# A change to a kernel

A Trainium2 kernel in Tile for eight cores. Each change is traced through the code before it is run; then its result is given, and at the end why.

## The inputs

From the reference program:

~~~python
kernel_name = 'mk_macaron_d1_jaxref_r8_64c3c9'
_drawn_inputs = setup_float32
def setup_float32(seed: int=0):
    np.random.seed(seed)
    _w = jnp.asarray
    def _L0_attn_setup():
        import jax, jax.numpy as jnp
        import numpy as np
        import math
        DIM = 128
        HEADS = 16
        DIM_K = DIM // HEADS
        SEQ = 256
        def _rope_tables(seq_len, dim):
            pos = jnp.arange(seq_len, dtype=jnp.float32)[:, None]
            freqs = jnp.exp(jnp.arange(0, dim, 2, dtype=jnp.float32) * (-math.log(10000.0) / dim))
            ang = pos * freqs
            return (jnp.cos(ang), jnp.sin(ang))
        def _apply_rope(x, cos, sin):
            even = x[..., ::2]
            odd = x[..., 1::2]
            return jnp.concatenate([even * cos - odd * sin, even * sin + odd * cos], axis=-1)
        key = jax.random.key(0)
        ks = jax.random.split(key, 6)
        B, S, D = (2, SEQ, DIM)
        scale = 1.0 / math.sqrt(D)
        return {'x': jax.random.normal(ks[0], (B, S, D), dtype=jnp.float32), 'wq': jax.random.normal(ks[1], (D, D), dtype=jnp.float32) * scale, 'wk': jax.random.normal(ks[2], (D, D), dtype=jnp.float32) * scale, 'wv': jax.random.normal(ks[3], (D, D), dtype=jnp.float32) * scale, 'wo_w': jax.random.normal(ks[4], (D, D), dtype=jnp.float32) * scale, 'wo_b': jax.random.normal(ks[5], (D,), dtype=jnp.float32) * 0.01}
    _L0_attn_in = _L0_attn_setup()
    def _L0_ffn_setup():
        import jax, jax.numpy as jnp
        import numpy as np
        E = 16
        K = 4
        B, S, H, I = (4, 128, 128, 256)
        key = jax.random.key(0)
        k0, k1, k2, k3 = jax.random.split(key, 4)
        scale = 0.02
        return {'hidden_states': jax.random.normal(k0, (B, S, H), jnp.float32), 'router_w': jax.random.normal(k1, (H, E), jnp.float32) * scale, 'router_b': jnp.zeros((E,), jnp.float32), 'w1': jax.random.normal(k2, (E, H, I), jnp.float32) * scale, 'b1': jnp.zeros((E, I), jnp.float32), 'w2': jax.random.normal(k3, (E, I, H), jnp.float32) * scale, 'b2': jnp.zeros((E, H), jnp.float32)}
    _L0_ffn_in = _L0_ffn_setup()
    _d = {'L0_attn_x': _L0_attn_in['x'], 'L0_attn_wq': _L0_attn_in['wq'], 'L0_attn_wk': _L0_attn_in['wk'], 'L0_attn_wv': _L0_attn_in['wv'], 'L0_attn_wo_w': _L0_attn_in['wo_w'], 'L0_attn_wo_b': _L0_attn_in['wo_b'], 'L0_ffn_router_w': _L0_ffn_in['router_w'], 'L0_ffn_router_b': _L0_ffn_in['router_b'], 'L0_ffn_w1': _L0_ffn_in['w1'], 'L0_ffn_b1': _L0_ffn_in['b1'], 'L0_ffn_w2': _L0_ffn_in['w2'], 'L0_ffn_b2': _L0_ffn_in['b2']}
    _x0 = _d['L0_attn_x']
    _d['L0_attn_x'] = jax.random.normal(jax.random.fold_in(jax.random.key(0), 1), (1, 2048, 128), dtype=_x0.dtype)
    del _x0
    return _d
def setup_float32(seed=0):
    import zlib
    import numpy as np
    out = dict(_drawn_inputs(seed))
    spreads = {'L0_ffn_router_b': (0.0, 0.1), 'L0_ffn_b1': (0.0, 0.8), 'L0_ffn_b2': (0.0, 0.1)}
    factors = {'L0_attn_wo_b': 4.698, 'L0_ffn_w1': 2.998, 'L0_ffn_w2': 2.694}
    for name, (base, spread) in spreads.items():
        noise = np.random.default_rng([zlib.crc32(name.encode()), seed]).standard_normal(out[name].shape)
        drawn = base * np.exp(spread * noise) if base else spread * noise
        out[name] = jnp.asarray(drawn.astype(out[name].dtype))
    for name, factor in factors.items():
        out[name] = (out[name] * factor).astype(out[name].dtype)
    return out
def setup_inputs():
    return {k: jnp.asarray(v).astype(jnp.bfloat16) for k, v in setup_float32(0).items()}
~~~

## The kernel

This version passes the check below.

~~~python
import math
import numpy as np
import concourse.bass as bass
from concourse import mybir
BF = mybir.dt.bfloat16
F32 = mybir.dt.float32
U32 = mybir.dt.uint32
ALU = mybir.AluOpType
ACTF = mybir.ActivationFunctionType
AX = mybir.AxisListType
E, I, H = 16, 256, 128
NH, DK = 16, 8
KC = 128 + NH * 9
LIMIT = 70.0
GROUPS = [list(range(8))]
def input_shard_spec():
    return {"L0_attn_x": (None, ("core_a", "core_b", "hbm"), None)}
def _rope_table():
    pos = np.arange(2048, dtype=np.float32)[:, None]
    freqs = np.exp(np.arange(0, 128, 2, dtype=np.float32) * (-math.log(10000.0) / 128)).astype(np.float32)
    ang = (pos * freqs).astype(np.float32)
    cos, sin = np.cos(ang), np.sin(ang)
    out = np.zeros((8, 128, 2, 256), np.float32)
    for r in range(8):
        for t in range(2):
            rows = r * 256 + 2 * np.arange(128) + t
            for half in range(2):
                out[r, half * 64:(half + 1) * 64, 0, t * 128:(t + 1) * 128] = cos[rows].T
                out[r, half * 64:(half + 1) * 64, 1, t * 128:(t + 1) * 128] = sin[rows].T
    return out.reshape(8, 128, 512)
def _consts():
    ident = np.eye(128, dtype=np.float32)
    mask = np.zeros((128, 4), np.float32)
    mask[np.arange(128), (np.arange(128) // 8) % 4] = 1.0
    iota = np.tile(np.arange(16, dtype=np.uint32), (128, 4)).view(np.float32)
    return np.concatenate([ident, mask, iota], axis=1)
def kernel(tc, ins, outs):
    nc = tc.nc
    ET = mybir.EngineType
    x_in = ins["L0_attn_x"]
    rope_dram = nc.inline_tensor(_rope_table(), name="rope_tab")
    const_dram = nc.inline_tensor(_consts(), name="const_tab")
    from contextlib import ExitStack
    with ExitStack() as ctx:
        P = ctx.enter_context(tc.sbuf_pool(name="persist", bufs=1))
        W = ctx.enter_context(tc.sbuf_pool(name="work", bufs=2))
        HB = ctx.enter_context(tc.sbuf_pool(name="hid", bufs=8))
        SM = ctx.enter_context(tc.sbuf_pool(name="small", bufs=4))
        PB = ctx.enter_context(tc.sbuf_pool(name="probs", bufs=4))
        PSP = ctx.enter_context(tc.psum_pool(name="ps", bufs=1))
        count = [0]
        def bank(b, shape, nm, dt=F32):
            count[0] += 1
            return PSP.tile(shape, dt, name=f"{nm}_{count[0]}", offset=2048 * b)
        x_bf = P.tile([128, 2, H], BF, name="x_bf")
        cst = P.tile([128, 196], F32, name="cst")
        ident = cst[:, 0:128]
        maskj = cst[:, 128:132]
        iota4 = cst[:, 132:196].bitcast(U32).rearrange("p (j e) -> p j e", j=4)
        b1p = P.tile([128, I], BF, name="b1p")
        ind = [P.tile([128, 4, 128], BF, name=f"ind{u}") for u in range(4)]
        warm = P.tile([128, 512], BF, name="warm")
        econ = P.tile([128, 3], F32, name="econ")
        nhalf = P.tile([128, 1], F32, name="nhalf")
        w1 = [P.tile([128, 4, I], BF, name=f"w1_{j}") for j in range(4)]
        w2 = [P.tile([128, 4, I], BF, name=f"w2_{j}") for j in range(4)]
        rw = P.tile([128, E], BF, name="rw")
        rwf = P.tile([128, E], F32, name="rwf")
        identb = P.tile([128, 128], BF, name="identb")
        maskT = P.tile([128, 4, 128], BF, name="maskT")
        rb = P.tile([128, E], BF, name="rb")
        b2r = P.tile([16, H], BF, name="b2r")
        wraw = P.tile([128, 4, 128], BF, name="wraw")
        wob = P.tile([128, H], BF, name="wob")
        rope = P.tile([128, 2, 256], F32, name="rope")
        nc.vector.memset(warm[:], 0.0)
        nc.vector.memset(b1p[:], 0.0)
        nc.gpsimd.memset(nhalf[:], -0.5)
        nc.gpsimd.memset(econ[:], math.e)
        def load_w1(j, eng):
            eng.dma_start(out=w1[j][:], in_=ins["L0_ffn_w1"][4 * j:4 * j + 4, :, :].rearrange("e h i -> h e i"))
        def load_w2(j, eng):
            eng.dma_start(out=w2[j][:], in_=ins["L0_ffn_w2"][4 * j:4 * j + 4, :, :].rearrange("e (p c) h -> p e (c h)", c=2))
        def row(ap, n):
            return ap.rearrange("(o e) -> o e", o=1).broadcast_to([128, n])
        pid = nc.partition_id()
        nc.sync.dma_start(out=x_bf[:], in_=x_in[0, :, :].rearrange("(p t) h -> p t h", t=2))
        nc.scalar.dma_start(out=b1p[0:16, :], in_=ins["L0_ffn_b1"][:, :])
        nc.sync.dma_start(out=cst[:], in_=const_dram[:, :])
        for i, n in enumerate(("wq", "wk", "wv", "wo_w")):
            nc.gpsimd.dma_start(out=wraw[:, i, :], in_=ins["L0_attn_" + n][:, :])
        load_w1(0, nc.sync)
        nc.sync.dma_start(out=rw[:], in_=ins["L0_ffn_router_w"][:, :])
        nc.sync.dma_start(out=rb[:], in_=row(ins["L0_ffn_router_b"][:], E))
        nc.scalar.preload_act_table(ACTF.Gelu)
        load_w1(1, nc.sync)
        load_w1(2, nc.sync)
        load_w2(0, nc.sync)
        nc.sync.dma_start(out=b2r[:], in_=ins["L0_ffn_b2"][:, :])
        load_w1(3, nc.sync)
        load_w2(1, nc.sync)
        load_w2(2, nc.sync)
        load_w2(3, nc.sync)
        nc.vector.tensor_copy(out=identb[:], in_=ident)
        nc.sync.dma_start(out=rope[:].rearrange("p a b -> p (a b)"), in_=rope_dram[bass.ds(pid, 1), :, :].rearrange("o p f -> (o p) f"))
        nc.sync.dma_start(out=wob[:], in_=row(ins["L0_attn_wo_b"][:], H))
        def ind_copy(u):
            nc.scalar.copy(out=ind[u][:], in_=ident[:, 4 * u:4 * u + 4].unsqueeze(2).broadcast_to([128, 4, 128]))
        pool_pid = nc.gpsimd.partition_id()
        pool_slot = [(pool_pid + (i + 1)) % 8 for i in range(7)]
        def warm_up(n, b):
            wps = bank(b, [128, 512], "wps")
            for _ in range(n):
                nc.tensor.matmul(wps[:], lhsT=warm[:, 0:128], rhs=warm[:], start=True, stop=True)
        warm_up(6, 7)
        def ln_stats(src):
            st = SM.tile([128, 6], F32, tag="st", name="st")
            nc.vector.bn_stats(out=st[:], in_=src)
            mv = SM.tile([128, 2], F32, tag="mv", name="mv")
            nc.vector.bn_aggr(out=mv[:], in_=st[:])
            rs = SM.tile([128, 1], F32, tag="rs", name="rs")
            ve = SM.tile([128, 1], F32, tag="ve", name="ve")
            nc.vector.tensor_scalar_add(ve[:], mv[:, 1:2], 1e-5)
            nc.gpsimd.tensor_tensor(out=rs[:], in0=ve[:], in1=nhalf[:], op=ALU.pow)
            return mv, rs
        def ln_apply(src, dst, mv, rs):
            nc.vector.tensor_scalar(out=dst, in0=src, scalar1=mv[:, 0:1], scalar2=rs[:], op0=ALU.subtract, op1=ALU.mult)
        class Moe:
            def __init__(self, t, xs, nm, xT, ps, hps, pos, engs, share=()):
                self.share = share
                self.t, self.xs, self.nm = t, xs, f"{nm}{t}"
                self.ps, self.hps, self.pos = ps, hps, pos
                self.xTf_copy, self.c_copy = engs
                self.hT, self.hp, self.po, self.added, self.pooled = {}, {}, {}, 0, False
                self.xT = xT[:, t * 128:(t + 1) * 128]
                self.acc = [P.tile([128, H], F32, name=f"acc{self.nm}_{k}") for k in range(3)]
            def pre(self):
                mv, rs = ln_stats(self.xs)
                yield
                xn = W.tile([128, H], F32, tag="xn", name="xn")
                ln_apply(self.xs, xn[:], mv, rs)
                yield
                ch = bank(self.ps, [128, 512], "ch")
                pt, pl, pc, pb = ch[:, 0:128], ch[:, 128:144], ch[0:16, 144:272], ch[:, 272:400]
                nc.tensor.transpose(out=pt, in_=xn[:], identity=ident)
                nc.vector.tensor_copy(out=self.xT, in_=pt)
                xTf = W.tile([128, H], F32, tag="xTf", name="xTf")
                self.xTf_copy(out=xTf[:], in_=pt)
                yield
                nc.tensor.matmul(pl, lhsT=xTf[:], rhs=rwf[:], start=True, stop=True)
                lg = SM.tile([128, E], F32, tag="lg", name="lg")
                nc.vector.tensor_tensor(out=lg[:], in0=pl, in1=rb[:], op=ALU.add)
                yield from self.weights(lg[:])
                yield
                nc.tensor.transpose(out=pc, in_=self.cw[:], identity=ident)
                cT = SM.tile([16, 128], BF, tag="cT", name="cT")
                self.c_copy(out=cT[:], in_=pc)
                yield
                nc.tensor.matmul(pb, lhsT=cT[:], rhs=b2r[:], start=True, stop=True)
                pbS = W.tile([128, H], F32, tag="pbS", name="pbS")
                self.c_copy(out=pbS[:], in_=pb)
                self.pool_add(pbS)
                yield
            def weights(self, lg):
                v8 = SM.tile([128, 8], F32, tag="v8", name="v8")
                nc.vector.max(out=v8[:], in_=lg)
                z = SM.tile([128, 3], F32, tag="z", name="z")
                nc.vector.tensor_tensor(out=z[:], in0=v8[:, 1:4], in1=v8[:, 0:1].broadcast_to([128, 3]), op=ALU.subtract)
                ez = P.tile([128, 4], F32, name=f"ez{self.nm}")
                nc.gpsimd.memset(ez[:, 0:1], 1.0)
                nc.gpsimd.tensor_tensor(out=ez[:, 1:4], in0=econ[:], in1=z[:], op=ALU.pow)
                i8 = SM.tile([128, 8], U32, tag="i8", name="i8")
                nc.vector.max_index(out=i8[:], in_max=v8[:], in_values=lg)
                eq = SM.tile([128, 4, E], F32, tag="eq", name="eq")
                nc.vector.tensor_tensor(out=eq[:], in0=iota4, in1=i8[:, 0:4].unsqueeze(2).broadcast_to([128, 4, E]), op=ALU.is_equal)
                yield
                ssum = SM.tile([128, 1], F32, tag="ssum", name="ssum")
                nc.vector.tensor_reduce(out=ssum[:], in_=ez[:], axis=AX.X, op=ALU.add)
                eqw = SM.tile([128, 4, E], F32, tag="eqw", name="eqw")
                nc.vector.tensor_tensor(out=eqw[:], in0=eq[:], in1=ez[:].unsqueeze(2).broadcast_to([128, 4, E]), op=ALU.mult)
                ri = SM.tile([128, 1], F32, tag="ri", name="ri")
                nc.vector.reciprocal(out=ri[:], in_=ssum[:])
                em = SM.tile([128, E], F32, tag="em", name="em")
                nc.vector.tensor_reduce(out=em[:], in_=eqw[:].rearrange("p j e -> p e j"), axis=AX.X, op=ALU.add)
                self.cw = P.tile([128, E], F32, name=f"cw{self.nm}")
                nc.vector.tensor_scalar(out=self.cw[:], in0=em[:], scalar1=ri[:], scalar2=0.5, op0=ALU.mult, op1=ALU.mult)
            def bias(self, u):
                hp = bank(self.hps[u], [128, 2, 4, 128], "hp")
                for c in range(2):
                    nc.tensor.matmul(hp[:, c, :, :], lhsT=b1p[:].rearrange("e (p c) -> e c p", c=2)[:, c, :],
                                     rhs=ind[u][:], start=True, stop=True, skip_group_check=True)
                self.hp[u] = hp
            def l1(self, u):
                if u not in self.hp:
                    self.bias(u)
                hp = self.hp.pop(u)
                for c in range(2):
                    for ee in range(4):
                        wt = w1[u][:, ee, :].rearrange("h (p c) -> h c p", c=2)
                        nc.tensor.matmul(hp[:, c, ee, :], lhsT=wt[:, c, :], rhs=self.xT, start=False, stop=True,
                                         skip_group_check=True)
                hT = HB.tile([128, 2, 4, 128], BF, tag="hT", name="hT")
                nc.scalar.activation(out=hT[:].rearrange("p c e n -> p (c e n)"), in_=hp[:].rearrange("p c e n -> p (c e n)"), func=ACTF.Gelu)
                self.hT[u] = hT
            def l2(self, u):
                hT = self.hT.pop(u)
                po = bank(self.pos[u], [128, 4, H], "po")
                for ee in range(4):
                    for c in range(2):
                        nc.tensor.matmul(po[:, ee, :], lhsT=hT[:, c, ee, :], rhs=w2[u][:, ee, c * 128:(c + 1) * 128],
                                         start=(c == 0), stop=(c == 1))
                self.po[u] = {ee: po[:, ee, :] for ee in range(4)}
            def pool_add(self, what):
                acc = self.acc[2][:]
                nc.gpsimd.tensor_tensor(out=acc, in0=acc if self.pooled else self.xs, in1=what[:], op=ALU.add)
                self.pooled = True
            def by_pool(self, po, cw):
                tmp = W.tile([128, H], F32, tag="tmp", name="tmp")
                nc.scalar.activation(out=tmp[:], in_=po, func=ACTF.Copy, scale=cw)
                self.pool_add(tmp)
            def add(self, u, ees=range(4)):
                po = self.po[u]
                for ee in ees:
                    if ee not in po:
                        continue
                    p, e = po.pop(ee), 4 * u + ee
                    cw = self.cw[:, e:e + 1]
                    if (u, ee) in self.share:
                        self.by_pool(p, cw)
                        continue
                    acc = self.acc[self.added % 2]
                    if self.added < 2:
                        nc.vector.tensor_scalar(out=acc[:], in0=p, scalar1=cw, scalar2=None, op0=ALU.mult)
                    else:
                        nc.vector.scalar_tensor_tensor(out=acc[:], in0=p, scalar=cw, in1=acc[:],
                                                       op0=ALU.mult, op1=ALU.add)
                    self.added += 1
            def merge(self):
                acc = self.acc[self.added % 2]
                nc.vector.tensor_tensor(out=acc[:], in0=acc[:], in1=self.acc[2][:], op=ALU.add)
                self.added += 1
            def add_last(self, u, y, other, send):
                po, (a, b, c) = self.po.pop(u), self.acc
                for ee, acc in ((0, a), (1, b), (2, a), (None, b), (3, a)):
                    if ee == 2:
                        other.final_sum(y[0][:])
                        send(0)
                    if ee is None:
                        nc.vector.tensor_tensor(out=b[:], in0=b[:], in1=c[:], op=ALU.add)
                    else:
                        nc.vector.scalar_tensor_tensor(out=acc[:], in0=po[ee], scalar=self.cw[:, 4 * u + ee:4 * u + ee + 1], in1=acc[:],
                                                       op0=ALU.mult, op1=ALU.add)
                self.final(y[1][:])
            def final(self, dst):
                nc.vector.tensor_tensor(out=dst, in0=self.acc[0][:], in1=self.acc[1][:], op=ALU.add)
        w1c = P.tile([128, E, I], BF, name="w1c")
        rwc = P.tile([128, E], BF, name="rwc")
        rw2 = P.tile([128, E], F32, name="rw2")
        xn2 = [P.tile([128, H], F32, name=f"xn2_{t}") for t in range(2)]
        c_dram = nc.dram_tensor("c_scratch", [E, 128], BF, kind="Internal")
        def fold_biases():
            nc.vector.tensor_tensor(out=rw2[:], in0=rwf[:], in1=rwc[:], op=ALU.subtract)
            nc.vector.tensor_copy(out=rw2[0:1, :], in_=rb[0:1, :])
            yield
            for j in range(4):
                for k in range(2):
                    w = w1[j][:, 2 * k:2 * k + 2, :]
                    nc.vector.tensor_tensor(out=w, in0=w, in1=w1c[:, 4 * j + 2 * k:4 * j + 2 * k + 2, :], op=ALU.subtract)
                nc.sync.dma_start(out=w1[j][0:1, :, :], in_=ins["L0_ffn_b1"][4 * j:4 * j + 4, :].rearrange("(o e) i -> o e i", o=1))
                yield
        class Moe2(Moe):
            def pre(self):
                mv, rs = ln_stats(self.xs)
                yield
                xn = xn2[self.t]
                ln_apply(self.xs[:, 1:H], xn[:, 1:H], mv, rs)
                ch = bank(self.ps, [128, 400], "ch")
                pt, pl, pc, pb = ch[:, 0:128], ch[:, 128:144], ch[0:16, 144:272], ch[:, 272:400]
                nc.tensor.transpose(out=pt, in_=xn[:], identity=ident)
                nc.vector.tensor_copy(out=self.xT, in_=pt)
                xTf = W.tile([128, H], F32, tag="xTf", name="xTf")
                self.xTf_copy(out=xTf[:], in_=pt)
                yield
                nc.tensor.matmul(pl, lhsT=xTf[:], rhs=rw2[:], start=True, stop=True)
                yield from self.weights(pl)
                yield
                nc.tensor.transpose(out=pc, in_=self.cw[:], identity=ident)
                self.cT = P.tile([16, 128], BF, name=f"cT2_{self.t}")
                self.c_copy(out=self.cT[:], in_=pc)
                if self.t == 1:
                    yield
                    nc.tensor.matmul(pb, lhsT=self.cT[:], rhs=b2r[:], start=True, stop=True)
                    pbS = W.tile([128, H], F32, tag="pbS", name="pbS")
                    act(out=pbS[:], in_=pb)
                    self.pool_add(pbS)
                else:
                    nc.sync.dma_start(out=c_dram[:, :], in_=self.cT[:])
                    self.cB = P.tile([128, E, 128], BF, name="cB")
                    nc.sync.dma_start(out=self.cB[:], in_=c_dram[:, :].rearrange("(o e) n -> o e n", o=1).broadcast_to([128, E, 128]))
                    yield
            def l1(self, u):
                hp = bank(self.hps[u], [128, 2, 4, 128], "hp")
                for c in range(2):
                    for ee in range(4):
                        wt = w1[u][:, ee, :].rearrange("h (p c) -> h c p", c=2)
                        nc.tensor.matmul(hp[:, c, ee, :], lhsT=wt[:, c, :], rhs=self.xT, start=True, stop=True)
                hT = HB.tile([128, 2, 4, 128], BF, tag="hT", name="hT")
                nc.scalar.activation(out=hT[:].rearrange("p c e n -> p (c e n)"), in_=hp[:].rearrange("p c e n -> p (c e n)"), func=ACTF.Gelu)
                self.hT[u] = hT
            def scale(self, u, eng, parts=range(2)):
                for i in parts:
                    h = self.hT[u][:, i, :, :]
                    eng.tensor_tensor(out=h, in0=h, in1=self.cB[:, 4 * u:4 * u + 4, :], op=ALU.mult)
            def l2_sum(self, u, first=False, last=False, chunks=(0, 1)):
                if first:
                    self.sum = bank(self.pos[0], [128, H], "posum")
                    nc.tensor.matmul(self.sum[:], lhsT=self.cT[:], rhs=b2r[:], start=True, stop=False)
                hT = self.hT[u]
                for c in chunks:
                    for ee in range(4):
                        nc.tensor.matmul(self.sum[:], lhsT=hT[:, c, ee, :], rhs=w2[u][:, ee, c * 128:(c + 1) * 128],
                                         start=False, stop=(last and c == 1 and ee == 3))
            def final_sum(self, dst):
                nc.vector.tensor_tensor(out=dst, in0=self.sum[:], in1=self.xs, op=ALU.add)
            def l2(self, u, shared=False):
                ees = [ee for ee in range(4) if ((u, ee) in self.share) == shared]
                po = bank((self.shared_bank if shared else self.pos)[u], [128, len(ees), H], "po")
                for i, ee in enumerate(ees):
                    for c in range(2):
                        nc.tensor.matmul(po[:, i, :], lhsT=self.hT[u][:, c, ee, :], rhs=w2[u][:, ee, c * 128:(c + 1) * 128],
                                         start=(c == 0), stop=(c == 1))
                    self.po.setdefault(u, {})[ee] = po[:, i, :]
            def add_shared(self, u):
                for ee in range(4):
                    if (u, ee) in self.share:
                        self.by_pool(self.po[u].pop(ee), self.cw[:, 4 * u + ee:4 * u + ee + 1])
        def step(g, n=1):
            for _ in range(n):
                next(g, None)
        wT = P.tile([128, 6, 128], BF, name="wT")
        def prep_weights(b):
            pw = bank(b, [128, 4, 128], "pw", BF)
            for i in range(4):
                nc.tensor.transpose(out=pw[:, i, :], in_=wraw[:, i, :], identity=identb[:])
            yield
            for i in (1, 0):
                if i == 0:
                    nc.vector.tensor_copy(out=wT[:, 4:6, :], in_=pw[:, 2:4, :])
                    yield
                pt = pw[:, i, :].rearrange("p (e two) -> p two e", two=2)
                copy = (act, dve)[i]
                copy(out=wT[:, 2 * i, :].rearrange("p (two e) -> p two e", two=2), in_=pt)
                if i:
                    nc.vector.tensor_scalar(out=wT[:, 2 * i + 1, 0:64], in0=pt[:, 1, :], scalar1=-1.0, scalar2=None, op0=ALU.mult)
                else:
                    nc.scalar.mul(wT[:, 2 * i + 1, 0:64], pt[:, 1, :], -1.0)
                copy(out=wT[:, 2 * i + 1, 64:128], in_=pt[:, 0, :])
            yield
        x1 = [P.tile([128, H], F32, name=f"x1_{t}") for t in range(2)]
        kv_own = [P.tile([128, KC + 2 * t], BF, name=f"kv_own{t}") for t in range(2)]
        kv_rem = [P.tile([128, 8, KC + 2 * t], BF, name=f"kv_rem{t}") for t in range(2)]
        qmax = P.tile([NH, 1], F32, name="qmax")
        kv_ord = [[P.tile([128, KC], BF, name=f"kv_ord{t}_{i}") for i in range(7)] for t in range(2)]
        qm = [P.tile([128, 4, 128], BF, name=f"qm{t}") for t in range(2)]
        def heads(ap, d):
            return ap.rearrange("p (h d) -> p h d", h=NH)
        qTs = []
        hm = P.tile([128, NH], BF, name="hm")
        with nc.allow_low_precision("0 and 1"):
            nc.vector.tensor_reduce(out=hm[:], in_=heads(ident, 8), axis=AX.X, op=ALU.add)
        def norms(tiles, b, dst):
            sq = W.tile([128, 2, 128], BF, tag="sq", name="sq")
            for i in range(2):
                nc.vector.tensor_tensor(out=sq[:, i, :], in0=tiles[i][:, 0:128], in1=tiles[i][:, 0:128], op=ALU.mult)
            yield
            ps = bank(b, [NH, 256], "norms")
            nc.tensor.matmul(ps[:], lhsT=hm[:], rhs=sq[:].rearrange("p a b -> p (a b)"), start=True, stop=True)
            nc.vector.tensor_reduce(out=dst, in_=ps[:], axis=AX.X, op=ALU.max)
        def qkv(t, cc, qb):
            mv, rs = ln_stats(x1[t][:])
            yield
            xn = W.tile([128, H], BF, tag="xnb", name="xnb")
            ln_apply(x1[t][:], xn[:], mv, rs)
            pt = bank(qb[0], [128, 128], "qkvt", BF)[:]
            nc.tensor.transpose(out=pt, in_=xn[:], identity=identb[:])
            xT2 = W.tile([128, H], BF, tag="xT2", name="xT2")
            nc.vector.tensor_copy(out=xT2[:], in_=pt)
            yield
            pk = bank(qb[0], [128, 3, 128], "kps")
            for ab in range(2):
                nc.tensor.matmul(pk[:, ab, :], lhsT=wT[:, 2 + ab, :], rhs=xT2[:], start=True, stop=True)
            def q_mm():
                pq = bank(qb[1], [128, 2, 128], "qps")
                for ab in range(2):
                    nc.tensor.matmul(pq[:, ab, :], lhsT=wT[:, ab, :], rhs=xT2[:], start=True, stop=True)
                return pq
            if qb[1] != qb[0]:
                pq = q_mm()
            nc.tensor.matmul(pk[:, 2, :], lhsT=xT2[:], rhs=wT[:, 4, :], start=True, stop=True)
            t1 = W.tile([128, 2, 128], F32, tag="t1", name="t1")
            nc.vector.tensor_tensor(out=t1[:], in0=pk[:, 0:2, :], in1=rope[:, :, t * 128:(t + 1) * 128], op=ALU.mult)
            nc.vector.tensor_tensor(out=kv_own[t][:, 0:128], in0=t1[:, 0, :], in1=t1[:, 1, :], op=ALU.add)
            (act, dve)[t](out=heads(kv_own[t][:, 128:KC], 9)[:, :, 0:8], in_=heads(pk[:, 2, :], 8))
            if t == 1:
                yield from norms([kv_own[0], kv_own[1]], qb[0], kv_own[1][0:NH, KC:KC + 1])
            recv = cc.sems[t]
            inc = cc.remote_dma_broadcast_einops(kv_rem[t][:], kv_own[t][:], remote_sem=recv, repeat="R p f -> S p R f")
            cc.wait_inc(recv, inc, acquire=[kv_rem[t][:]])
            if qb[1] == qb[0]:
                yield
                pq = q_mm()
            t2 = W.tile([128, 2, 128], F32, tag="t2", name="t2")
            nc.vector.tensor_tensor(out=t2[:], in0=pq[:], in1=rope[:, :, t * 128:(t + 1) * 128], op=ALU.mult)
            qT = W.tile([128, 128], BF, tag="qT", name="qT")
            nc.vector.tensor_tensor(out=qT[:], in0=t2[:, 0, :], in1=t2[:, 1, :], op=ALU.add)
            nc.vector.tensor_tensor(out=qm[t][:], in0=qT[:].unsqueeze(1).broadcast_to([128, 4, 128]), in1=maskT[:], op=ALU.mult)
            qTs.append(qT)
            if t == 1:
                yield from norms(qTs, qb[0], qmax[:])
            yield
        def reorder(t):
            for i in range(7):
                nc.gpsimd.tensor_copy(out=kv_ord[t][i][:], in_=kv_rem[t][:, bass.ds(pool_slot[i], 1), 0:KC].rearrange("p o f -> p (o f)"))
        scale = 1.0 / math.sqrt(DK)
        att = [P.tile([128, H], BF, name=f"att{t}") for t in range(2)]
        x2 = [P.tile([128, H], F32, name=f"x2_{t}") for t in range(2)]
        xw = [P.tile([128, H], F32, name=f"xw_{t}") for t in range(2)]
        class Attn:
            groups, lag = [], []
            sizes = [2, 2] + 40 * [3] + [2, 2]
            turn = 0
            def __init__(self, qt):
                self.qt = qt
                self.pv = bank(3 + qt, [128, NH, 9], "pv")
                self.n = 0
            def feed(self, src):
                for g in range(4):
                    Attn.groups.append((self, src, g, self.n == 0, self.n == 63))
                    self.n += 1
                while Attn.turn < len(Attn.sizes) and len(Attn.groups) >= Attn.sizes[Attn.turn]:
                    Attn.score_tile()
            @staticmethod
            def score_tile():
                n = Attn.sizes[Attn.turn]
                now, Attn.groups = Attn.groups[:n], Attn.groups[n:]
                sc = bank((0, 5)[Attn.turn % 2], [128, n, 4, 128], "sc")
                Attn.turn += 1
                for i, (at, src, g, _, _) in enumerate(now):
                    rows = slice(32 * g, 32 * g + 32)
                    nc.tensor.matmul(sc[:, i, :, :], lhsT=src[rows, 0:128], rhs=qm[at.qt][rows, :, :], start=True, stop=True)
                pr = PB.tile([128, 12, 128], BF, tag="pr", name="pr")
                nc.scalar.activation(out=pr[:, 0:4 * n, :], in_=sc[:].rearrange("p a b c -> p (a b) c"), func=ACTF.Exp, scale=scale)
                def pv():
                    for i, (at, src, g, first, last) in enumerate(now):
                        for hh in range(4):
                            nc.tensor.matmul(at.pv[:, 4 * g + hh, :], lhsT=pr[:, 4 * i + hh, :], rhs=heads(src[:, 128:KC], 9)[:, 4 * g + hh, :],
                                             start=(first and hh == 0), stop=(last and hh == 3), skip_group_check=True)
                Attn.lag.append(pv)
                if len(Attn.lag) > 2:
                    Attn.lag.pop(0)()
            @staticmethod
            def drain():
                while Attn.lag:
                    Attn.lag.pop(0)()
        FB = ctx.enter_context(tc.sbuf_pool(name="fallback", bufs=1))
        def safe_heads():
            kmax = FB.tile([NH, 1], F32, name="kmax")
            nc.vector.tensor_reduce(out=kmax[:], in_=kv_rem[1][0:NH, :, KC:KC + 1], axis=AX.XY, op=ALU.max)
            ok = FB.tile([NH, 1], F32, name="ok")
            nc.vector.tensor_scalar(out=ok[:], in0=kmax[:], scalar1=qmax[:], scalar2=(LIMIT / scale) ** 2, op0=ALU.mult, op1=ALU.is_lt)
            ones = FB.tile([NH, 128], F32, name="ones")
            nc.vector.memset(ones[:], 1.0)
            ps = bank(4, [128, 1], "safe")
            yield
            nc.tensor.matmul(ps[:], lhsT=ones[:], rhs=ok[:], start=True, stop=True)
            safe = FB.tile([128, 1], mybir.dt.int32, name="safe")
            nc.vector.tensor_copy(out=safe[:], in_=ps[:])
            nc.vector.tensor_scalar(out=unsafe[:], in0=ps[:], scalar1=NH - 0.5, scalar2=None, op0=ALU.is_lt)
            yield
            yield nc.values_load(safe[0:1, 0:1], engines=(ET.DVE, ET.Pool, ET.SP), min_val=0, max_val=NH, skip_runtime_bounds_check_because="a count of heads")
        unsafe = FB.tile([128, 1], U32, name="unsafe")
        att_max = [FB.tile([128, H], BF, name=f"att_max{t}") for t in range(2)]
        q_dram = nc.dram_tensor("q_scratch", [2, 128, 128], BF, kind="Internal")
        k_dram = nc.dram_tensor("k_scratch", [128, 16, 128], BF, kind="Internal")
        w_dram = nc.dram_tensor("w_scratch", [128, 128], BF, kind="Internal")
        wo1 = P.tile([128, 128], BF, name="wo1")
        v_dram = nc.dram_tensor("v_scratch", [128, 16, 128], BF, kind="Internal")
        def fallback(srcs):
            dma = nc.sync.dma_start
            qn = []
            with nc.allow_non_contiguous_dma("a transpose through DRAM"):
                for t in range(2):
                    dma(out=q_dram[t, :, :], in_=qTs[t][:])
                    qb = FB.tile([128, 128], BF, name=f"fqb{t}")
                    dma(out=qb[:], in_=q_dram[t, :, :].rearrange("d q -> q d"))
                    qn.append(FB.tile([128, 128], F32, name=f"fq{t}"))
                    nc.vector.tensor_copy(out=qn[t][:], in_=qb[:])
                for i, src in enumerate(srcs):
                    dma(out=k_dram[:, i, :], in_=src[:, 0:128])
                    vc = FB.tile([128, 128], BF, tag="fvc", name="fvc")
                    nc.vector.tensor_copy(out=heads(vc[:], 8), in_=heads(src[:, 128:KC], 9)[:, :, 0:8])
                    dma(out=v_dram[:, i, :].rearrange("d k -> k d"), in_=vc[:])
            for h in range(NH):
                def row_bc(dram, d, out):
                    dma(out=out, in_=dram[8 * h + d:8 * h + d + 1, :, :].rearrange("o i k -> o (i k)").broadcast_to([128, 2048]))
                k_bc = FB.tile([128, 8, 2048], BF, tag="fbck", name="fbck")
                for d in range(8):
                    row_bc(k_dram, d, k_bc[:, d, :])
                for t in range(2):
                    sc = FB.tile([128, 2048], F32, tag="fsc", name="fsc")
                    for d in range(8):
                        q = qn[t][:, 8 * h + d:8 * h + d + 1]
                        if d == 0:
                            nc.vector.tensor_scalar(out=sc[:], in0=k_bc[:, d, :], scalar1=q, scalar2=None, op0=ALU.mult)
                        else:
                            nc.vector.scalar_tensor_tensor(out=sc[:], in0=k_bc[:, d, :], scalar=q, in1=sc[:], op0=ALU.mult, op1=ALU.add)
                    mx = FB.tile([128, 1], F32, tag="fmx", name="fmx")
                    nc.vector.tensor_reduce(out=mx[:], in_=sc[:], axis=AX.X, op=ALU.max)
                    nc.vector.tensor_scalar(out=sc[:], in0=sc[:], scalar1=mx[:], scalar2=scale, op0=ALU.subtract, op1=ALU.mult)
                    pr = sc
                    nc.gpsimd.tensor_tensor(out=pr[:], in0=econ[:, 0:1].broadcast_to([128, 2048]), in1=sc[:], op=ALU.pow)
                    o = FB.tile([128, 10], F32, tag="fo", name="fo")
                    nc.vector.tensor_reduce(out=o[:, 8:9], in_=pr[:], axis=AX.X, op=ALU.add)
                    for d in range(8):
                        v_bc = FB.tile([128, 2048], BF, tag="fbcv", name="fbcv")
                        row_bc(v_dram, d, v_bc[:])
                        w = FB.tile([128, 2048], F32, tag="fw", name="fw")
                        nc.vector.tensor_tensor(out=w[:], in0=pr[:], in1=v_bc[:], op=ALU.mult)
                        nc.vector.tensor_reduce(out=o[:, d:d + 1], in_=w[:], axis=AX.X, op=ALU.add)
                    nc.vector.reciprocal(out=o[:, 9:10], in_=o[:, 8:9])
                    nc.vector.tensor_scalar(out=att_max[t][:, 8 * h:8 * h + 8], in0=o[:, 0:8], scalar1=o[:, 9:10], scalar2=None, op0=ALU.mult)
            dma(out=w_dram[:, :], in_=wT[:, 5, :])
            bc = FB.tile([128, 128, 128], BF, tag="fbck", name="fbcw")
            dma(out=bc[:].rearrange("p a b -> p (a b)"), in_=w_dram[:, :].rearrange("(o d) e -> o (d e)", o=1).broadcast_to([128, 128 * 128]))
            am = FB.tile([128, H], F32, name="fam")
            nc.vector.tensor_copy(out=am[:], in_=att_max[1][:])
            for d in range(128):
                nc.vector.scalar_tensor_tensor(out=xw[1][:], in0=bc[:, d, :], scalar=am[:, d:d + 1], in1=xw[1][:], op0=ALU.mult, op1=ALU.add)
            nc.vector.memset(wo1[:], 0.0)
            nc.vector.memset(qm[1][:], 0.0)
        def post(qt, at):
            pv = at.pv
            rc = SM.tile([128, NH], F32, tag="rc", name="rc")
            nc.vector.reciprocal(out=rc[:], in_=pv[:, :, 8])
            nc.vector.tensor_tensor(out=heads(att[qt][:], 8), in0=pv[:, :, 0:8], in1=rc[:].unsqueeze(2).broadcast_to([128, NH, DK]), op=ALU.mult)
            if qt == 0:
                nc.vector.copy_predicated(out=att[0][:], mask=unsafe[:].broadcast_to([128, H]), data=att_max[0][:])
            yield
            ps = bank(3 + qt, [128, 512], "wops")
            pt, po = ps[:, 0:64].bitcast(BF), ps[:, 64:192]
            nc.tensor.transpose(out=pt, in_=att[qt][:], identity=identb[:])
            aT = W.tile([128, H], BF, tag="aT", name="aT")
            nc.vector.tensor_copy(out=aT[:], in_=pt)
            yield
            nc.tensor.matmul(po, lhsT=aT[:], rhs=(wT[:, 5, :], wo1[:])[qt], start=True, stop=True)
            nc.vector.tensor_tensor(out=x2[qt][:], in0=po, in1=xw[qt][:], op=ALU.add)
            yield
        ctx.enter_context(tc.manual_schedule(engines={ET.PE, ET.Activation, ET.Pool, ET.SP}))
        act, dve, pcopy = nc.scalar.copy, nc.vector.tensor_copy, nc.gpsimd.tensor_copy
        xT = P.tile([128, 256], BF, name="xT_a")
        mA = Moe(0, x_bf[:, 0, :], "a", xT, 6, (0, 2, 4, 0), (2, 7, 2, 6), (act, act), share=((0, 3), (1, 3), (2, 3)))
        mB = Moe(1, x_bf[:, 1, :], "a", xT, 3, (4, 0, 4, 0), (7, 2, 4, 3), (act, dve))
        gA, gB, pw = mA.pre(), mB.pre(), prep_weights(7)
        with tc.manual_schedule(engines={ET.DVE}):
            ind_copy(0)
            step(gA)
            step(gB)
            ind_copy(1)
            nc.scalar.copy(out=rwf[:], in_=rw[:])
            for u in (2, 3):
                pcopy(out=ind[u][:], in_=ident[:, 4 * u:4 * u + 4].unsqueeze(2).broadcast_to([128, 4, 128]))
            mA.bias(0)
            step(gA)
            step(gB)
            step(gA)
            step(pw)
            mA.l1(0)
            mA.bias(1)
            step(gA)
            mA.l1(1)
            step(pw)
            mA.l1(2)
            step(gA)
            pcopy(out=maskT[:], in_=maskj.unsqueeze(2).broadcast_to([128, 4, 128]))
            for t in range(2):
                nc.gpsimd.memset(kv_own[t][:, 128:], 1.0)
            for t in range(2):
                nc.gpsimd.memset(att_max[t][:], 0.0)
            for t in range(2):
                nc.gpsimd.memset(xn2[t][:, 0:1], 1.0)
            step(pw)
            mA.bias(3)
            mA.l2(0)
            mA.l1(3)
            step(gA)
            mA.add(0)
            mA.l2(1)
            step(gB)
            step(gA)
            mA.add(1)
            mA.l2(2)
            mA.add(2)
            mA.l2(3)
            mB.l1(0)
            mA.add(3)
            mA.merge()
            mA.final(x1[0][:])
            with tc.collective(replica_groups=GROUPS, shared_outs=[kv_rem[0][:], kv_rem[1][:]], sems=2) as cc:
                qA, qB = qkv(0, cc, (6, 5)), qkv(1, cc, (4, 4))
                mB.l1(1)
                step(qA)
                step(gB)
                mB.l1(2)
                step(qA)
                mB.l2(0)
                step(gB)
                step(qA)
                mB.l1(3)
                mB.l2(1)
                mB.l2(2)
                a0 = Attn(0)
                a0.feed(kv_own[0])
                step(gB)
                step(gB)
                mB.l2(3)
                for u in (0, 1, 3, 2):
                    mB.add(u)
                mB.merge()
                reorder(0)
                mB.final(x1[1][:])
                for i in range(7):
                    a0.feed(kv_ord[0][i])
                    step(qB)
                reorder(1)
        nc.gpsimd.tensor_copy(out=wo1[:], in_=wT[:, 5, :])
        nc.gpsimd.memset(w1c[:, 0, 0:1], 0.0)
        nc.sync.dma_start(out=w1c[:], in_=ins["L0_ffn_w1"][:, 0, :].rearrange("(o e) i -> o e i", o=1).broadcast_to([128, E, I]))
        nc.sync.dma_start(out=rwc[:], in_=ins["L0_ffn_router_w"][0:1, :].broadcast_to([128, E]))
        for t in range(2):
            nc.gpsimd.tensor_tensor(out=xw[t][:], in0=x1[t][:], in1=wob[:], op=ALU.add)
        srcs = [kv_own[0], kv_own[1]] + [kv_ord[t][i] for t in range(2) for i in range(7)]
        a0.feed(kv_own[1])
        for i in range(7):
            a0.feed(kv_ord[1][i])
            if i == 1:
                checks = safe_heads()
                step(checks)
            if i == 2:
                step(checks)
            if i == 3:
                safe = next(checks)
            if i == 4:
                with tc.If(safe < NH):
                    fallback(srcs)
        a1 = Attn(1)
        fold = fold_biases()
        xT = P.tile([128, 256], BF, name="xT_b")
        mA = Moe2(0, x2[0][:], "b", xT, 3, (2, 0, 5, 2), (7,), (dve, dve))
        mB = Moe2(1, x2[1][:], "b", xT, 4, (0, 2, 5, 0), (3, 2, 5, 0), (dve, act), share=((1, 2), (1, 3), (2, 3)))
        mB.shared_bank = (None, 6, 3)
        def rest(m, t, at):
            yield from post(t, at)
            for n, _ in enumerate(m.pre()):
                yield
        rA, rB = rest(mA, 0, a0), rest(mB, 1, a1)
        for i, src in enumerate(srcs):
            a1.feed(src)
            if i >= 1:
                step(rA)
            if i in (3, 5, 7, 9, 11):
                step(fold)
        for _ in rA:
            pass
        mA.l1(0)
        Attn.drain()
        y = [P.tile([128, H], BF, name=f"y{t}") for t in range(2)]
        yall = P.tile([128, 8, 2, H], BF, name="yall")
        ctx.enter_context(tc.manual_schedule(engines={ET.DVE}))
        with tc.collective(replica_groups=GROUPS, shared_outs=[yall[:]], sems=2) as cc:
            def send(t):
                inc = cc.remote_dma_broadcast_einops(yall[:, :, t, :], y[t][:], remote_sem=cc.sems[t], repeat="R p f -> S p R f")
                cc.wait_inc(cc.sems[t], inc, acquire=[yall[:, :, t, :]])
            pool, vec = nc.gpsimd, nc.vector
            step(rB)
            mA.l1(1)
            step(rB)
            warm_up(1, 7)
            step(rB)
            mA.l1(2)
            mA.scale(0, pool, (0,))
            step(rB)
            mA.scale(0, vec, (1,))
            mA.scale(1, vec, (0,))
            mA.l1(3)
            mA.l2_sum(0, first=True, chunks=(0,))
            step(rB)
            mA.l2_sum(0, chunks=(1,))
            mA.scale(2, pool, (0,))
            mA.scale(1, vec, (1,))
            mA.scale(2, vec, (1,))
            mB.l1(0)
            step(rB)
            mA.scale(3, vec)
            mB.l1(1)
            mB.l1(2)
            mA.l2_sum(1)
            mB.l1(3)
            step(rB)
            mB.l2(0)
            mB.add(0)
            mB.l2(1)
            step(rB)
            mB.l2(1, shared=True)
            mB.add_shared(1)
            mB.l2(2)
            mA.l2_sum(2)
            mB.l2(3)
            mB.l2(2, shared=True)
            mB.add_shared(2)
            step(rB)
            mB.add(1)
            mB.add(2)
            mA.l2_sum(3, last=True)
            mB.add_last(3, y, mA, send)
            send(1)
        nc.sync.dma_start(out=outs[0][0, :, :].rearrange("(r p t) h -> p r (t h)", r=8, t=2), in_=yall[:].rearrange("p r t h -> p r (t h)"))
~~~

## The check

Each version is built for the chip and then run in the instruction-level simulator with its race detector on. The run must end, and the outputs must be finite and agree with the reference within bounds. A version can fail by a data race, a semaphore race, a deadlock, NaN or inf, wrong values, a read of memory that it has not written, or a refusal by the build. The simulator fills memory that was never written with NaN and refuses most reads of bytes that still belong to an earlier tile. Tile gives a tile its slot at its first write; tiles of one tag take their slots in the order in which the code first writes them, while other ready work may be reordered; a deadlock over slots is found when the kernel is built.

## Change 1, to the kernel above

~~~diff
--- before.py
+++ after.py
@@ -106,8 +106,6 @@
         nc.sync.dma_start(out=wob[:], in_=row(ins["L0_attn_wo_b"][:], H))
         def ind_copy(u):
             nc.scalar.copy(out=ind[u][:], in_=ident[:, 4 * u:4 * u + 4].unsqueeze(2).broadcast_to([128, 4, 128]))
-        pool_pid = nc.gpsimd.partition_id()
-        pool_slot = [(pool_pid + (i + 1)) % 8 for i in range(7)]
         def warm_up(n, b):
             wps = bank(b, [128, 512], "wps")
             for _ in range(n):
@@ -126,7 +124,9 @@
         def ln_apply(src, dst, mv, rs):
             nc.vector.tensor_scalar(out=dst, in0=src, scalar1=mv[:, 0:1], scalar2=rs[:], op0=ALU.subtract, op1=ALU.mult)
         class Moe:
-            def __init__(self, t, xs, nm, xT, ps, hps, pos, engs, share=()):
+            def __init__(self, t, xs, nm, xT, ps, hps, pos, engs, share=(), host=None):
+                self.host = host
+                self.fine = host is not None
                 self.share = share
                 self.t, self.xs, self.nm = t, xs, f"{nm}{t}"
                 self.ps, self.hps, self.pos = ps, hps, pos
@@ -140,13 +140,19 @@
                 xn = W.tile([128, H], F32, tag="xn", name="xn")
                 ln_apply(self.xs, xn[:], mv, rs)
                 yield
-                ch = bank(self.ps, [128, 512], "ch")
-                pt, pl, pc, pb = ch[:, 0:128], ch[:, 128:144], ch[0:16, 144:272], ch[:, 272:400]
+                if self.host is None:
+                    ch = self.ch = bank(self.ps, [128, 512], "ch")
+                    pt = ch[:, 0:128]
+                else:
+                    pt = self.host.ch[:, 272:400]
                 nc.tensor.transpose(out=pt, in_=xn[:], identity=ident)
                 nc.vector.tensor_copy(out=self.xT, in_=pt)
                 xTf = W.tile([128, H], F32, tag="xTf", name="xTf")
                 self.xTf_copy(out=xTf[:], in_=pt)
                 yield
+                if self.host is not None:
+                    ch = bank(self.ps, [128, 512], "ch")
+                pl, pc, pb = ch[:, 128:144], ch[0:16, 144:272], ch[:, 272:400]
                 nc.tensor.matmul(pl, lhsT=xTf[:], rhs=rwf[:], start=True, stop=True)
                 lg = SM.tile([128, E], F32, tag="lg", name="lg")
                 nc.vector.tensor_tensor(out=lg[:], in0=pl, in1=rb[:], op=ALU.add)
@@ -159,6 +165,7 @@
                 nc.tensor.matmul(pb, lhsT=cT[:], rhs=b2r[:], start=True, stop=True)
                 pbS = W.tile([128, H], F32, tag="pbS", name="pbS")
                 self.c_copy(out=pbS[:], in_=pb)
+                yield
                 self.pool_add(pbS)
                 yield
             def weights(self, lg):
@@ -176,12 +183,18 @@
                 yield
                 ssum = SM.tile([128, 1], F32, tag="ssum", name="ssum")
                 nc.vector.tensor_reduce(out=ssum[:], in_=ez[:], axis=AX.X, op=ALU.add)
+                if self.fine:
+                    yield
                 eqw = SM.tile([128, 4, E], F32, tag="eqw", name="eqw")
                 nc.vector.tensor_tensor(out=eqw[:], in0=eq[:], in1=ez[:].unsqueeze(2).broadcast_to([128, 4, E]), op=ALU.mult)
+                if self.fine:
+                    yield
                 ri = SM.tile([128, 1], F32, tag="ri", name="ri")
                 nc.vector.reciprocal(out=ri[:], in_=ssum[:])
                 em = SM.tile([128, E], F32, tag="em", name="em")
                 nc.vector.tensor_reduce(out=em[:], in_=eqw[:].rearrange("p j e -> p e j"), axis=AX.X, op=ALU.add)
+                if self.fine:
+                    yield
                 self.cw = P.tile([128, E], F32, name=f"cw{self.nm}")
                 nc.vector.tensor_scalar(out=self.cw[:], in0=em[:], scalar1=ri[:], scalar2=0.5, op0=ALU.mult, op1=ALU.mult)
             def bias(self, u):
@@ -399,6 +412,8 @@
             nc.tensor.matmul(pk[:, 2, :], lhsT=xT2[:], rhs=wT[:, 4, :], start=True, stop=True)
             t1 = W.tile([128, 2, 128], F32, tag="t1", name="t1")
             nc.vector.tensor_tensor(out=t1[:], in0=pk[:, 0:2, :], in1=rope[:, :, t * 128:(t + 1) * 128], op=ALU.mult)
+            if t == 0:
+                yield
             nc.vector.tensor_tensor(out=kv_own[t][:, 0:128], in0=t1[:, 0, :], in1=t1[:, 1, :], op=ALU.add)
             (act, dve)[t](out=heads(kv_own[t][:, 128:KC], 9)[:, :, 0:8], in_=heads(pk[:, 2, :], 8))
             if t == 1:
@@ -411,8 +426,12 @@
                 pq = q_mm()
             t2 = W.tile([128, 2, 128], F32, tag="t2", name="t2")
             nc.vector.tensor_tensor(out=t2[:], in0=pq[:], in1=rope[:, :, t * 128:(t + 1) * 128], op=ALU.mult)
+            if t == 0:
+                yield
             qT = W.tile([128, 128], BF, tag="qT", name="qT")
             nc.vector.tensor_tensor(out=qT[:], in0=t2[:, 0, :], in1=t2[:, 1, :], op=ALU.add)
+            if t == 0:
+                yield
             nc.vector.tensor_tensor(out=qm[t][:], in0=qT[:].unsqueeze(1).broadcast_to([128, 4, 128]), in1=maskT[:], op=ALU.mult)
             qTs.append(qT)
             if t == 1:
@@ -558,8 +577,8 @@
         ctx.enter_context(tc.manual_schedule(engines={ET.PE, ET.Activation, ET.Pool, ET.SP}))
         act, dve, pcopy = nc.scalar.copy, nc.vector.tensor_copy, nc.gpsimd.tensor_copy
         xT = P.tile([128, 256], BF, name="xT_a")
-        mA = Moe(0, x_bf[:, 0, :], "a", xT, 6, (0, 2, 4, 0), (2, 7, 2, 6), (act, act), share=((0, 3), (1, 3), (2, 3)))
-        mB = Moe(1, x_bf[:, 1, :], "a", xT, 3, (4, 0, 4, 0), (7, 2, 4, 3), (act, dve))
+        mA = Moe(0, x_bf[:, 0, :], "a", xT, 6, (0, 2, 4, 0), (2, 7, 3, 4), (act, act), share=[(1, ee) for ee in range(4)])
+        mB = Moe(1, x_bf[:, 1, :], "a", xT, 6, (0, 2, 0, 2), (7, 2, 3, 4), (act, dve), host=mA)
         gA, gB, pw = mA.pre(), mB.pre(), prep_weights(7)
         with tc.manual_schedule(engines={ET.DVE}):
             ind_copy(0)
@@ -573,60 +592,70 @@
             step(gA)
             step(gB)
             step(gA)
-            step(pw)
             mA.l1(0)
             mA.bias(1)
             step(gA)
             mA.l1(1)
             step(pw)
+            step(pw)
+            step(gB)
             mA.l1(2)
+            step(pw)
             step(gA)
             pcopy(out=maskT[:], in_=maskj.unsqueeze(2).broadcast_to([128, 4, 128]))
             for t in range(2):
                 nc.gpsimd.memset(kv_own[t][:, 128:], 1.0)
-            for t in range(2):
-                nc.gpsimd.memset(att_max[t][:], 0.0)
-            for t in range(2):
-                nc.gpsimd.memset(xn2[t][:, 0:1], 1.0)
-            step(pw)
+            pool_pid = nc.gpsimd.partition_id()
+            pool_slot = [(pool_pid + (i + 1)) % 8 for i in range(7)]
             mA.bias(3)
             mA.l2(0)
             mA.l1(3)
             step(gA)
             mA.add(0)
-            mA.l2(1)
-            step(gB)
-            step(gA)
-            mA.add(1)
             mA.l2(2)
             mA.add(2)
+            mA.l2(1)
+            mA.add(1)
+            step(gA)
+            step(gA)
             mA.l2(3)
-            mB.l1(0)
             mA.add(3)
             mA.merge()
             mA.final(x1[0][:])
+            mB.l1(0)
             with tc.collective(replica_groups=GROUPS, shared_outs=[kv_rem[0][:], kv_rem[1][:]], sems=2) as cc:
-                qA, qB = qkv(0, cc, (6, 5)), qkv(1, cc, (4, 4))
+                qA, qB = qkv(0, cc, (4, 5)), qkv(1, cc, (4, 4))
                 mB.l1(1)
                 step(qA)
                 step(gB)
                 mB.l1(2)
                 step(qA)
-                mB.l2(0)
+                step(qA)
+                step(gB)
+                step(qA)
+                step(gB)
+                step(qA)
                 step(gB)
                 step(qA)
                 mB.l1(3)
-                mB.l2(1)
-                mB.l2(2)
                 a0 = Attn(0)
                 a0.feed(kv_own[0])
                 step(gB)
+                mB.l2(0)
                 step(gB)
+                step(gB)
+                mB.l2(1)
+                mB.l2(2)
                 mB.l2(3)
-                for u in (0, 1, 3, 2):
+                reorder(0)
+                step(gB)
+                for t in range(2):
+                    nc.gpsimd.memset(att_max[t][:], 0.0)
+                for t in range(2):
+                    nc.gpsimd.memset(xn2[t][:, 0:1], 1.0)
+                for u in range(4):
                     mB.add(u)
                 mB.merge()
-                reorder(0)
                 mB.final(x1[1][:])
                 for i in range(7):
                     a0.feed(kv_ord[0][i])
~~~

### Trace

1. The hunks, in order.
 - `pool_pid`/`pool_slot` leave the setup.
 - `Moe.__init__` gains `host` and `fine`.
 - `Moe.pre`: with a host, the transpose target is `self.host.ch[:, 272:400]`, and the own `ch` bank is taken one segment later.
 - A yield is added between the `pbS` copy and `pool_add`.
 - `weights` gets three yields when `fine`.
 - `qkv` gets three yields for t == 0.
 - `mA`: `ps` 6, `pos` (2, 7, 3, 4), `share` all of u = 1. `mB`: `ps` 3 becomes 6, `hps` (0, 2, 0, 2), `pos` (7, 2, 3, 4), `host=mA`.
 - Driver: the `pw`, `gB`, l2 and add order changes, and the `pool_pid` lines land after the `kv_own` memsets. `qkv(0, cc, (4, 5))` replaces banks (6, 5). The `att_max` and `xn2` memsets and `reorder(0)` move inside the collective.

2. Moved Pool lines. `pool_slot` is read first in `reorder(0)`, which comes after its new place. `att_max` is read by `copy_predicated` in `post` and written in `fallback`, both after the new memsets. `xn2[t][:, 0:1]` is read by `Moe2.pre`, much later. These close by program order.

3. Segments of `prep_weights`: P1 is the transposes, P2 the i = 1 copies plus `wT[:, 4:6]`, P3 the i = 0 copies on ScalarE. The new driver steps `pw` twice after `mA.l1(1)` and once after `mA.l1(2)`, three in all. All of `wT` is written before `qkv`.

4. Segments of `gA`: A1 stats, A2 apply, A3 transpose, A4 `pl` and the first half of `weights`, A5 `cw`, A6 `pc`, A7 `pb`, A8 `pool_add`. Steps before the collective: four of them run A1 to A4, the one after `mA.l1(2)` is A5, the one after `mA.l1(3)` is A6, and the new pair before `mA.l2(3)` is A7 and A8. All eight run. `cw` is ready (A5) before `mA.add(0)`.

5. Does the shared u = 1 break the sum? `mA.add(1)` sends four products through `by_pool` before `pool_add(pbS)`. The first takes `self.xs` as `in0`, since `pooled` is false, and later ones take `acc[2]`. The vector adds are u = 0, 2, 3, so `added` is 12, and `merge` folds `acc[2]` into `acc[0]`; `final` adds `acc[1]`. The four `tmp` tiles in two slots wait only on Pool reads whose operands are ready. The sum is right.

6. Banks of `mA`. `hp` tiles are 4 KiB: u = 0 in 0-1, u = 1 in 2-3, u = 2 in 4-5, u = 3 in 0-1. `po(0)` is in bank 2 and `po(2)` in bank 3, after the Gelu of u = 1. `po(1)` is in bank 7, after P3 has read `pw`. `po(3)` is in bank 4, after the Gelu of u = 2. Each earlier tile's last accessor precedes in code order, so these close.

7. The borrowed region. B3 (the `gB` step after the two `pw` steps) transposes into `mA.ch[:, 272:400]`, and `xT` and `xTf` read it. A7 writes `pb` in the same columns later, in the same tile, so the dependency is tracked. The new `ch` of `mB`, also bank 6, is first written at B4, inside the collective, after A7's copy of `pb`. The handover from `mA.ch` to `mB.ch` closes.

8. `qkv(0)` segments: stats; transpose and `xT2`; `pk`, `pq`, `t1`; the `kv_own` write, the send and `t2`; `qT`; `qm`. Six `step(qA)` calls stand before `a0.feed(kv_own[0])`: one after `mB.l1(1)`, four between `mB.l1(2)` and the last `gB` step before `mB.l1(3)`, and one after that step. `qm[0]` is therefore written before the first score matmul. Bank 4 is free after `mA.add(3)`; bank 5 holds `pq`, last read by `t2`.

9. Segments of `gB`: B1 stats, B2 apply, B3 transpose, B4 `ch`, `pl` and `eq`, B5 `ssum`, B6 `eqw`, B7 `em`, B8 `cw`, B9 `pc` transpose and `cT`, B10 `pb` and `pbS`, B11 `pool_add`. Steps before the collective give B1 to B3. In the collective: the step after the first `step(qA)` is B4, the three interleaved with `qA` before `mB.l1(3)` are B5, B6 and B7. Then comes `a0.feed(kv_own[0])`. After it: B8, `mB.l2(0)`, B9, B10.

10. Which banks does that feed write? `feed` appends four groups. `sizes` starts 2, 2, so two score tiles are made at once. Turn 0 uses bank 0 with n = 2: 2·4·128·4 = 4096 bytes, banks 0-1. Turn 1 uses `bank((0, 5)[1], [128, 2, 4, 128], "sc")`: offset 10240 to 14336, banks 5 and 6. Bank 6 starts at 12288, and `mB.ch` has lived at 12288 to 14336 since B4.

11. Is `mB.ch` finished by then? No. B9 runs `nc.tensor.transpose(out=pc, in_=self.cw[:], identity=ident)` and B10 runs `nc.tensor.matmul(pb, lhsT=cT[:], ...)`, both into that `ch`, both after the feed in code order. `self.cw` itself is only made in B8. In the version before, `mB` had `ps` 3, and bank 6 held `mA.ch` and then `kps`, both finished by this feed; moving `ps` to 6 together with the later B9 and B10 makes the overlap.

12. Can the order of TensorE escape it? `tc.manual_schedule(engines={ET.PE, ...})` keeps TensorE in the written order. The first matmul of the turn 1 score tile needs bytes 10240 to 14336, so it needs the release of `mB.ch`. That release depends on all accessors of `ch`, including the `pc` transpose, the `pb` matmul and the copies reading them. Those two TensorE instructions are behind the score matmul in the same queue. Each waits for the other, on any timing, so the cycle is found at the build.

13. Remaining places. `po(2)` of `mB` in bank 3 is read by `mB.add(2)` before the first `pv` write: the lag list holds two tiles after the own feed, and `pv` is first issued in the next feed. `po(3)` in bank 4 is read by `mB.add(3)` before `qB` gets its first step. `po(0)` in bank 7 is read before turn 3 takes banks 5-7. `po(1)` in bank 2 is read before turn 2 takes banks 0-2. All of these close.

14. Weighing. The only fault found is the turn 1 score tile overlapping the still-live `mB.ch` in bank 6, with TensorE in fixed order. It does not depend on timing, and no instruction reaches the data before it. The forecast is a deadlock over the PSUM slot, met when the kernel is built; a report of an access to a tile already replaced is the less likely form.

Verdict before the run: it deadlocks (chance of passing: 4 in 100).

### Result

The version deadlocked.

~~~text
concourse.bass_interp.DeadlockException: Deadlock detected!
Tile sc_22_546 (needed by I-547, InstMatmult from kernel.py::469) is waiting for a slot of tag 'offset=10240 bytes=4096 bufs=1 align_bytes=32' of pool 'ps' (bufs=1); live tiles on the bytes of that tag's free slots: ch_14_467.
If tiles on the same bytes must be live at the same time, give one of them other bytes, for example with offset= or a larger ring window.
Core 0, ins I-548, InstMatmult from kernel.py::469 deadlocked waiting for instruction I-547, InstMatmult from kernel.py::469 to start in instruction I-548
Core 0, ins I-550, InstActivation from kernel.py::471 deadlocked waiting for instruction I-547, InstMatmult from kernel.py::469 to complete in instruction I-550
Core 0, ins I-550, InstActivation from kernel.py::471 deadlocked waiting for instruction I-548, InstMatmult from kernel.py::469 to complete in instruction I-550
Core 0, ins I-554, InstMatmult from kernel.py::223 deadlocked waiting for instruction I-548, InstMatmult from kernel.py::469 to start in instruction I-554
Core 0, ins I-555, InstMatmult from kernel.py::223 deadlocked waiting for instruction I-554, InstMatmult from kernel.py::223 to start in instruction I-555
Core 0, ins I-556, InstMatmult from kernel.py::223 deadlocked waiting for instruction I-555, InstMatmult from kernel.py::223 to start in instruction I-556
Core 0, ins I-558, InstMatmult from kernel.py::223 deadlocked waiting for instruction I-557, InstMatmult from concourse/kernel
~~~

## Trying a fix

Step 11 found it: `sc_22_546` at offset 10240 with 4096 bytes takes banks 5 and 6, and live `ch_14_467` is the `ch` of `mB` in bank 6. Exchanging its bank with that of `qkv(0)` keeps the change's order.

~~~diff
--- before.py
+++ after.py
@@ -579,5 +579,5 @@
         xT = P.tile([128, 256], BF, name="xT_a")
         mA = Moe(0, x_bf[:, 0, :], "a", xT, 6, (0, 2, 4, 0), (2, 7, 3, 4), (act, act), share=[(1, ee) for ee in range(4)])
-        mB = Moe(1, x_bf[:, 1, :], "a", xT, 6, (0, 2, 0, 2), (7, 2, 3, 4), (act, dve), host=mA)
+        mB = Moe(1, x_bf[:, 1, :], "a", xT, 4, (0, 2, 0, 2), (7, 2, 3, 4), (act, dve), host=mA)
         gA, gB, pw = mA.pre(), mB.pre(), prep_weights(7)
         with tc.manual_schedule(engines={ET.DVE}):
@@ -625,5 +625,5 @@
             mB.l1(0)
             with tc.collective(replica_groups=GROUPS, shared_outs=[kv_rem[0][:], kv_rem[1][:]], sems=2) as cc:
-                qA, qB = qkv(0, cc, (4, 5)), qkv(1, cc, (4, 4))
+                qA, qB = qkv(0, cc, (6, 5)), qkv(1, cc, (4, 4))
                 mB.l1(1)
                 step(qA)
~~~

Bank 4 holds `po(3)` of `mA`, read before B4, then `mB.ch` through B10, then `po(3)` of `mB`, read before `qB` starts. Bank 6 passes from `mA.ch`, finished at A7, to `qkvt` and `kps`, both read before the own feed. No other tile claims bank 4 between B4 and B10. The remaining risk is a fault in the reordered Pool work that the build deadlock hid. Chance of passing: 90 in 100.

The patched version passed the check.

The run confirms that the patched version builds and agrees with the reference in the simulator; it was not run on a chip. It cures the fault: `mB.ch` and the turn 1 score tile no longer share bytes. It gives up two bank choices of the change, as `ps` of `mB` is 4 and the `qkv(0)` line is back at (6, 5), and keeps its order of steps. The two edits were tested only together.

## Why change 1 failed

Tiles placed by offset that overlap take their bytes in the order of their first writes, each after the last use of the earlier one. With TensorE in written order, no use of the earlier tile may be queued behind the later tile's first matmul. Before the change `ch` of `mB` sat in bank 3, outside banks 5 and 6, and the earlier tiles of bank 6 were finished by the feed.

On a chip. The build stops while the instructions are being ordered, so no program exists and nothing reaches a chip.

The trace in hindsight. The forecast was right, by the real cause. Steps 10 to 12 decided it.

Step 11 is inexact in the words "bank 6 held `mA.ch` and then `kps`". The old bank 6 held `mA.ch`, then `po(3)` of `mA`, then `qkvt` and `kps`; all were done by the feed, so its conclusion stands. In that old version `pc` and `pb` of `mB` also came after the feed, so the overlap needed the move of `ps` from 3 to 6, and no later placing of those two steps.

Step 1 is inexact in one point that does not touch the verdict: `reorder(0)` already stood inside the collective, after `mB.merge()`, and the change only moves it earlier there. The result settles the doubt left in step 14: a deadlock, not a report of a replaced tile. The patched version passed with the order of steps untouched, so other banks are enough to remove the fault.

To carry over. When a change moves a PSUM tile to another bank under a fixed TensorE order, list by byte range every other tile that is first written between that tile's first and last access, and every earlier tile that is still used after that tile's first write, including multi-bank tiles that start in a lower bank. None of them may share its bytes if a use of the earlier tile depends on the later tile's first matmul or is queued behind it.
